# A change to a kernel

A Trainium2 kernel in raw Bass. Each change is traced through the code before it is run; then its result is given, and at the end why.

## The inputs

From the reference program:

~~~python
kernel_name = 'mk_decoder_preln_d4_seqx_r8_30cd80'
~~~

The reference program's inputs, by name, type and shape:

~~~text
x: float32 [8, 128, 256]
ctx_2048: float32 [8, 128, 256]
mask_BxS2_if1: int32 [8, 128]
mask_BxS2_bk0: bool [8, 128]
L0_attn_Wu: float32 [256, 256]
L0_attn_bu: float32 [256]
L0_attn_Wv: float32 [256, 256]
L0_attn_bv: float32 [256]
L0_attn_Wg1: float32 [64, 256]
L0_attn_bg1: float32 [64]
L0_attn_Wg2: float32 [256, 64]
L0_attn_bg2: float32 [256]
L0_attn_conv_w: float32 [256, 1, 3]
L0_attn_conv_b: float32 [256]
L0_xattn_w: float32 [256]
L0_xattn_u: float32 [256]
L0_ffn_router_w: float32 [32, 256]
L0_ffn_gate_w: float32 [32, 96, 256]
L0_ffn_up_w: float32 [32, 96, 256]
L0_ffn_down_w: float32 [32, 256, 96]
L1_attn_Wq: float32 [256, 256]
L1_attn_Wk: float32 [256, 64]
L1_attn_Wv: float32 [256, 64]
L1_attn_Wo: float32 [256, 256]
L1_xattn_wq: float32 [256, 2048]
L1_xattn_wk: float32 [256, 512]
L1_xattn_wv: float32 [256, 512]
L1_xattn_wo: float32 [2048, 256]
L1_xattn_wk_ctx: float32 [256, 512]
L1_xattn_wv_ctx: float32 [256, 512]
L1_xattn_q_norm_w: float32 [128]
L1_xattn_k_norm_w: float32 [128]
L1_ffn_gate_w: float32 [256, 8]
L1_ffn_gate_b: float32 [8]
L1_ffn_expert_w: float32 [8, 256, 256]
L1_ffn_expert_b: float32 [8, 256]
L2_attn_W_in: float32 [256, 1288]
L2_attn_conv_w: float32 [768, 4]
L2_attn_conv_b: float32 [768]
L2_attn_dt_bias: float32 [8]
L2_attn_A_log: float32 [8]
L2_attn_D_param: float32 [8]
L2_attn_norm_w: float32 [512]
L2_attn_W_out: float32 [512, 256]
L2_xattn_w_q: float32 [256, 256]
L2_xattn_w_k: float32 [64, 256]
L2_xattn_w_v: float32 [64, 256]
L2_xattn_w_o: float32 [256, 256]
L2_xattn_b_o: float32 [256]
L2_ffn_w_gate: float32 [1024, 256]
L2_ffn_w_up: float32 [1024, 256]
L2_ffn_w_down: float32 [256, 1024]
L3_attn_in_proj_w: float32 [2112, 256]
L3_attn_conv1d_weight: float32 [1536, 1, 4]
L3_attn_conv1d_bias: float32 [1536]
L3_attn_z_bias: float32 [512]
L3_attn_D: float32 [64]
L3_attn_out_proj_w: float32 [256, 512]
L3_ffn_Wr: float32 [16, 256]
L3_ffn_br: float32 [16]
L3_ffn_W1: float32 [1024, 256]
L3_ffn_W2: float32 [256, 1024]
~~~

## The kernel

This version passes the check below. Parts that the changes do not touch are left out, as marked.

~~~python
from contextlib import ExitStack
import numpy as np
import concourse.bass as bass
from concourse import mybir
P = 128
NB = 8
D = 256
N = NB * P
G = 512
BANKS = 8
NEG = -1e30
LOW, IMM = -3.0e38, -3.3e38
# ... lines 13 to 15 left out
F32 = mybir.dt.float32
BF16 = mybir.dt.bfloat16
CST = dict(ident=128, tri=128, strict=128, ones=128, causal=128, cos1=128, sin1=128,
           cosx=128, sinx=128, nf=512, first=128, blk=4)
VEC = dict(bu=2, bv=2, bg1=1, bg2=2, cw0=6, cb0=2, w=2, u=2, rw0=64, qn=1, kn=1, qns=1, kns=1,
           cw2=24, cb2=6, nw2=4, cw3=48, cb3=12, gate_b=8, dt_bias=8, A_log=8, D2=8, D3=64,
           br=16, z_bias=4, b_o=256, eps5=1, eps6=1, one=1, zero=1)
W_L0A = dict(WuT=512, WvT=512, g1T=128, g2T=256)
W_QUAD = dict(gate_up=4 * 384, down=3 * 256)
W_L1A = dict(q=512, qs=512, k=512, ks=512, v=128, o=512)
W_L1X = dict(q=4096, k=1024, v=1024, kc=1024, vc=1024, o=4096)
W_L1F = dict(gate=16, e=4096)
W_L2A = dict(inp=2 * 1288, out=1024)
W_L2X = dict(q=512, k=512, v=128, o=512)
W_L2F = dict(gate=2048, up=2048, down=2048)
W_L3A = dict(inp=2 * 2112, out=1024)
W_L3F = dict(r=32, w1=2048, w2=2048)
NE = 32
EI = 96
KV, XH = 4, 16
UNITS = NB * 8
ROUNDS = -(-UNITS // 3)
EXP_COLS = 640
QUADS = NE // 4
QUAD_COLS = sum(W_QUAD.values())
# ... lines 41 to 47 stand in the diff
ARENA_B = 12288
V_WINDOWS = sum(W_L1A.values())
def offsets(sizes):
    at, out = 0, {}
    for name, n in sizes.items():
        out[name] = (at, at + n)
        at += n
    return out, at
def plans():
    ln = [("ln", g, c) for g in range(2) for c in range(2)]
    out = [("o", bp) for bp in range(4)]
    p = {}
    guv = [[(k, rc, g) for g in range(2) for k in ("gate", "u", "v")] for rc in range(2)]
    p["l0a"] = ln + [("h", g) for g in range(2)] + guv[0] + [("ctx", g, c) for g in range(2) for c in range(2)] + guv[1] + out
    l = list(ln)
    for b in range(NB + 2):
        if b < NB:
            l += [("kc", b), ("vc", b)]
        if b >= 2:
            l += [("kt", b - 2)]
    p["l0x"] = l + out
    l = list(ln) + [("r",), ("rt",)] + [("acc", bp) for bp in range(4)]
    for m in range(CHUNKS):
        l += [(k, m, g) for g in range(2) for k in ("gate", "up")]
        l += [("wt",)] if m == 0 else []
# ... lines 73 to 192 left out
def build(nc, a, out):
    plan = plans()
    job_of, bank_of, use_of = banks(plan)
    with ExitStack() as ctx:
# ... lines 197 to 204 left out
        XN = sb("XN", NB * D)
# ... lines 206 to 232 left out
        down_done, side_by_side = sem("down_done"), sem("side_by_side")
        y_out = sem("y_out")
        ctx_w_in, kc_in, vc_in = sem("ctx_w_in"), [sem(f"kc_in{i}") for i in range(2)], [sem(f"vc_in{g}") for g in range(2)]
        parked = [sem(f"parked{i}") for i in range(3)]
        k_park = nc.dram_tensor("k_park", (NB, P, G), F32, kind="Internal").ap()
        v_park = nc.dram_tensor("v_park", (NB, P, G), F32, kind="Internal").ap()
        x_final = sem("x_final")
        class Handoff:
            def __init__(self, name):
                self.sem, self.given, self.taken = sem(name), 0, 0
            def give(self):
                self.given += 1
                return 1
            def next(self):
                self.taken += 1
                return self.taken
        act_to_pe, dve_to_pe = Handoff("act_to_pe"), Handoff("dve_to_pe")
        act_to_dve, dve_to_act = Handoff("act_to_dve"), Handoff("dve_to_act")
        dve_to_pool, pool_to_dve, pool_own = Handoff("dve_to_pool"), Handoff("pool_to_dve"), sem("pool_own")
        tables_ready, queries_out = sem("tables_ready"), Handoff("queries_out")
        halves_ready, steps_ready, rates_ready = sem("halves_ready"), sem("steps_ready"), sem("rates_ready")
        half_steps, turned, head_squares, head_roots = Handoff("half_steps"), Handoff("turned"), Handoff("head_squares"), Handoff("head_roots")
        to_turn, key_normed, key_rooted = Handoff("to_turn"), Handoff("key_normed"), Handoff("key_rooted")
        key_squares, key_roots, scaled_keys, to_park = Handoff("key_squares"), Handoff("key_roots"), Handoff("scaled_keys"), Handoff("to_park")
        weight_sums, weight_scales, weights_ready = sem("weight_sums"), sem("weight_scales"), sem("weights_ready")
# ... lines 258 to 264 stand in the diff
        def stepper(name):
            own, latest = Handoff(name), []
            def step(to=own):
                if isinstance(to, int):
                    latest[:] = [bank_free[bank_of[to]], use_of[to] + 1]
                else:
                    to.give()
                    latest[:] = [to.sem, to.given]
                return latest[0], 1
            return step, lambda: tuple(latest)
        dve_step, dve_last = stepper("dve_own")
        act_step, act_last = stepper("act_own")
        def bank(j, rows=P, cols=G):
            return PS[0:rows, bank_of[j] * G:bank_of[j] * G + cols]
        def full(j):
            return bank_full[bank_of[j]], use_of[j] + 1
        def freed(j):
            return bank_free[bank_of[j]], use_of[j] + 1
        block = ctx.enter_context(nc.Block())
        MAGIC = float(3 << 22)
        def r3(ap, b):
            return ap.rearrange("p (a b) -> p a b", b=b)
        def xt(c, lo, hi, T=None):
            return (T or XT)[:, c * N + lo:c * N + hi]
        sm = lambda lo, n: small[:, lo:lo + n]
# ... lines 290 to 294 left out
        def wk(lo, n, p0=0, p1=P):
            return work[p0:p1, lo:lo + n]
        def wkb(lo, n, p0=0, p1=P):
            return work[p0:p1, lo:lo + n // 2].bitcast(BF16)
# ... lines 299 to 303 left out
        parts, parts_t, pick = wkb(16384, NB * 96), wkb(16896, N, 0, 96), wkb(17408, 1024, 0, 96)
# ... lines 305 to 348 left out
        def l3a_step(n):
            return XN[:, (n % 4) * G:(n % 4 + 1) * G] if n % 4 < 2 else wk(15360 + (n % 4 - 2) * G, G)
# ... lines 351 to 354 left out
        def l2f_normed(g):
            return C[:, 0:1024] if g == 0 else XN[:, 1024:2048]
        def l2f_whole(g):
            return C[:, 1024:1536].bitcast(BF16) if g == 0 else wkb(8704, 1024)
        def l2f_xt(g):
            return C[:, 1536:2048].bitcast(BF16) if g == 0 else wkb(9216, 1024)
# ... lines 361 to 364 left out
        from_half = XN[:, 1024:2048]
        def l1x_p(u):
            return wk(16384, 1024) if u % 2 == 0 else XN[:, 0:1024]
        def l1x_pt(u):
            return wk(17408, 1024) if u % 2 == 0 else XN[:, 1024:2048]
# ... lines 370 to 446 left out
        def _(pool):
            both = WA[:, V_WINDOWS:V_WINDOWS + 2072 + 56]
            pool_steps = [1]
            nc.gpsimd.memset(sm(112, 4), -0.5).then_inc(pool_own, 1)
            pool.wait_ge(pool_own, 1)
            nc.gpsimd.memset(head_power, -0.5).then_inc(pool_own, 1)
            pool.wait_ge(pool_own, 2)
            pool_steps[0] += 1
            def roots():
                for g in range(2):
                    pool.wait_ge(dve_to_pool.sem, dve_to_pool.next())
                    var = r3(sm(64 + 8 * g, 8), 2)[:, :, 1]
                    nc.gpsimd.tensor_scalar(sm(116 + 4 * g, 4), var, 1e-5, None, ALU.add).then_inc(pool_own, 1)
                    pool_steps[0] += 1
                    pool.wait_ge(pool_own, pool_steps[0])
                    nc.gpsimd.tensor_tensor(sm(88 + 4 * g, 4), sm(116 + 4 * g, 4), sm(112, 4), ALU.pow).then_inc(pool_to_dve.sem, pool_to_dve.give())
# ... lines 463 to 481 left out
            for b in range(NB):
                pool.wait_ge(key_squares.sem, key_squares.next())
                nc.gpsimd.tensor_scalar(sm(320 + 4 * b, 4), sm(288 + 4 * b, 4), 1.0 / P, 1e-6, ALU.mult, ALU.add).then_inc(pool_own, 1)
                pool_steps[0] += 1
                pool.wait_ge(pool_own, pool_steps[0])
                nc.gpsimd.tensor_tensor(sm(352 + 4 * b, 4), sm(320 + 4 * b, 4), sm(112, 4), ALU.pow).then_inc(key_roots.sem, key_roots.give())
# ... lines 488 to 501 left out
            def turn(q, cos, sin):
# ... lines 503 to 505 left out
                nc.gpsimd.tensor_tensor(h(t, 0), h(q, 64), bc(sin, 64, 64), ALU.mult).then_inc(pool_own, 1)
                nc.gpsimd.tensor_tensor(h(t, 64), h(q, 0), bc(sin, 0, 64), ALU.mult).then_inc(pool_own, 1)
                pool_steps[0] += 2
                pool.wait_ge(pool_own, pool_steps[0])
                nc.gpsimd.tensor_tensor(q, q, bc(cos, 0, P), ALU.mult).then_inc(pool_own, 1)
                pool_steps[0] += 1
                pool.wait_ge(pool_own, pool_steps[0])
                nc.gpsimd.tensor_tensor(q, q, t, ALU.add).then_inc(pool_own, 1)
                pool_steps[0] += 1
                pool.wait_ge(pool_own, pool_steps[0])
            pool.wait_ge(wb_in, 16)
            pool.wait_ge(key_rooted.sem, key_rooted.next())
            for w in range(8):
# ... lines 519 to 527 left out
                if w == 0:
                    pool.sem_inc(turned.sem, turned.give())
                else:
                    nc.gpsimd.tensor_tensor(kk, kk, r3(l1x_root, P), ALU.mult).then_inc(turned.sem, turned.give())
                lo = w % 4 * 16
                pool.wait_ge(head_squares.sem, head_squares.next())
                nc.gpsimd.tensor_scalar(sm(768 + lo, 16), sm(768 + lo, 16), P * 1e-6, None, ALU.add).then_inc(pool_own, 1)
                pool_steps[0] += 1
                pool.wait_ge(pool_own, pool_steps[0])
                nc.gpsimd.tensor_tensor(sm(640 + lo, 16), sm(768 + lo, 16), head_power, ALU.pow).then_inc(head_roots.sem, head_roots.give())
# ... lines 538 to 546 left out
            for b in range(NB):
                pool.wait_ge(gate_squares.sem, gate_squares.next())
                nc.gpsimd.tensor_scalar(sm(144 + b, 1), sm(144 + b, 1), 1.0 / 512, 1e-5, ALU.mult, ALU.add).then_inc(pool_own, 1)
                pool_steps[0] += 1
                pool.wait_ge(pool_own, pool_steps[0])
                nc.gpsimd.tensor_tensor(sm(152 + b, 1), sm(144 + b, 1), sm(112, 1), ALU.pow).then_inc(gate_roots.sem, gate_roots.give())
# ... lines 553 to 555 left out
            for i, n in enumerate(("gate", "up", "down")):
                w = W(WB, W_L2F, n)
                for step in range(3):
                    if done:
                        pool.wait_ge(weights_ready, done)
                    if step == 0:
                        ins = nc.gpsimd.tensor_scalar(w, w, sm(139 + i, 1), MAGIC, ALU.mult, ALU.add)
                    elif step == 1:
                        ins = nc.gpsimd.tensor_scalar(w, w, MAGIC - 1.0, MAGIC + 1.0, ALU.max, ALU.min)
                    else:
                        ins = nc.gpsimd.tensor_scalar(wq[:, i * 2048:(i + 1) * 2048], w, MAGIC, None, ALU.subtract)
                    ins.then_inc(weights_ready, 1)
                    done += 1
            def next_step(ins):
                ins.then_inc(pool_own, 1)
                pool_steps[0] += 1
                pool.wait_ge(pool_own, pool_steps[0])
            for g in range(2):
                pool.wait_ge(dve_to_pool.sem, dve_to_pool.next())
                var, rstd, t = r3(sm(64 + 8 * g, 8), 2)[:, :, 1], sm(88 + 4 * g, 4), sm(116 + 4 * g, 4)
                next_step(nc.gpsimd.tensor_scalar(t, var, 1e-5, None, ALU.add))
                nc.gpsimd.tensor_tensor(rstd, t, sm(112, 4), ALU.pow).then_inc(pool_to_dve.sem, pool_to_dve.give())
                pool.wait_ge(pool_to_dve.sem, pool_to_dve.given)
                next_step(nc.gpsimd.tensor_tensor(t, var, rstd, ALU.mult))
                next_step(nc.gpsimd.tensor_tensor(t, t, rstd, ALU.mult))
                next_step(nc.gpsimd.tensor_scalar(t, t, 1e-6, None, ALU.add))
                nc.gpsimd.tensor_tensor(sm(152 + 4 * g, 4), t, sm(112, 4), ALU.pow).then_inc(rms_to_dve.sem, rms_to_dve.give())
            def hidden_rms(g):
                t = sm(116 + 4 * g, 4)
                pool.wait_ge(squares_to_pool.sem, 4 * g + 4)
                next_step(nc.gpsimd.tensor_scalar(t, sm(144 + 4 * g, 4), 1.0 / 1024, 1e-6, ALU.mult, ALU.add))
# ... lines 587 to 618 stand in the diff
                scale(b)
            roots()
            pool.wait_ge(halves_ready, 2)
            pool.wait_ge(steps_ready, 1)
            pool.wait_ge(*full(job_of["l3a", "ln", 1, 1]))
            for half in range(2):
                lo, other = 64 * half, 64 - 64 * half
                nc.gpsimd.tensor_copy(dt_exchanged[lo:lo + 64, :], wk(14336, 512, other, other + 64)).then_inc(halves_ready, 1)
                pool.wait_ge(halves_ready, 3 + half)
            for i in range(4):
                nc.gpsimd.memset(l3a_x(i), 0.0).then_inc(windows_zero, 1)
            for g in range(2):
                if g:
                    pool.wait_ge(*full(job_of["l3a", "yb", 0, 7]))
                for i in range(4):
                    lo = 14336 + (4 * g + i) * 64
                    nc.gpsimd.tensor_copy(r3(wk(10240 + i * G, G), 8), wk(lo, 64).unsqueeze(2).to_broadcast([P, 64, 8])).then_inc(rates_ready, 1)
                for u in range(32):
                    n = 32 * g + u
                    if n >= 4:
                        pool.wait_ge(*full(job_of["l3a", "seg", (n - 4) // 32, (n - 4) % 32]))
                    steps = dt_exchanged[:, n * 8:n * 8 + 8] if n % 2 else wk(14336 + n * 8, 8)
                    nc.gpsimd.tensor_tensor(r3(l3a_step(n), 64), steps.unsqueeze(2).to_broadcast([P, 8, 64]),
                                            tri_halves.unsqueeze(1).to_broadcast([P, 8, 64]), ALU.mult).then_inc(half_steps.sem, half_steps.give())
            for layer in ("l3x", "l3f"):
                roots()
        @block.tensor
        def _(pe):
# ... lines 647 to 668 left out
            def ln(layer, halves=(0, 1)):
                transposes(layer, "ln", XN, True, halves)
# ... lines 671 to 691 left out
            def quantised_transposes(layer, g):
                pe.wait_ge(whole_input.sem, whole_input.next())
                o = begin(layer, "qt", g).bitcast(BF16)
                for c in range(2):
                    for i in range(4):
                        ins = nc.tensor.transpose(o[:, c * G + i * P:c * G + (i + 1) * P], l2f_whole(g)[:, i * D + c * P:i * D + (c + 1) * P], identb[:, :])
                end(ins)
            def heads(layer, wo, pad):
                kbd = r3(wk(0, 8 * N), N)
                for key in heads_plan(SUMS_AT if layer == "l2x" else None):
# ... lines 702 to 709 left out
                    if key[0] == "s":
# ... lines 711 to 723 left out
                        for u, o in zip(units, os):
                            r, b, c = 32 * (u % 4), u // 8, u // 4 % 2
                            end(mm(r3(o, P), XN[r:r + 32, c * N + b * P:c * N + (b + 1) * P],
# ... lines 727 to 1019 left out
            for b in range(NB + 4):
                if b < NB:
                    pe.wait_ge(decay_steps.sem, decay_steps.next())
                    for hh in range(2):
                        o = begin("l2a", "seg", b, hh)
                        end(mm(o, cst("strict"), XN[:, (b % 2) * 1024 + hh * G:(b % 2) * 1024 + (hh + 1) * G], True, True))
# ... lines 1026 to 1056 left out
                        o = begin("l2x", n, c, g)
                        end(from_xt(o, P, g, lambda cc: w2(n, cc * D + c * P, cc * D + c * P + P), T))
            values("l2x", w2("v"), CT)
            pe.wait_ge(act_to_pe.sem, act_to_pe.next())
            pe.wait_ge(act_to_pe.sem, act_to_pe.next())
            for g in range(2):
                o = begin("l2x", "mask", g)
                for i in range(4):
                    ins = mm(o[:, i * P:(i + 1) * P], onesb[:, :], pad1[:, (4 * g + i) * P:(4 * g + i + 1) * P], True, True)
                end(ins)
            for g in range(2):
                pe.wait_ge(*freed(J("l2x", "mask", g)))
            heads("l2x", w2("o"), masks)
            pe.wait_ge(weights_ready, 9)
            for what, b in quantised_order():
                if what == "qt":
                    quantised_transposes("l2f", 1)
                if what == "in":
                    g, t = b // 4, b % 4 * P
                    for h in range(2):
                        for i, n in enumerate(("gate", "up")):
                            o = begin("l2f", n, b, h)
                            for c in range(2):
                                pe.wait_ge(*freed(J("l2f" if g else "l2x", "qt", g)))
                                ins = mm(o, l2f_xt(g)[:, c * G + t:c * G + t + P],
# ... lines 1082 to 1088 stand in the diff
                        ins = nc.tensor.transpose(o[:, m * P:(m + 1) * P], wkb(14336, 8192)[:, b * 1024 + m * P:b * 1024 + (m + 1) * P],
                                                  identb[:, :])
                    end(ins)
                if what == "o":
                    o = begin("l2f", "o", b)
                    pe.wait_ge(*freed(J("l2f", "ht", b)))
                    ht = XT[:, :].bitcast(BF16)
                    for m in range(8):
                        ins = mm(o[:, 0:D], ht[:, (b % 4) * 1024 + m * P:(b % 4) * 1024 + (m + 1) * P],
                                 wq[:, 4096 + m * D:4096 + (m + 1) * D], m == 0, m == 7)
                    end(ins)
            ln("l3a")
            pe.wait_ge(wa_in, 80)
            wi, wo = W(WA, W_L3A, "inp"), W(WA, W_L3A, "out")
            o = begin("l3a", "dt")
            need_xt("l3a", 0)
            need_xt("l3a", 1)
            for b in range(NB):
                for c in range(2):
                    ins = mm(o[:, b * 64:(b + 1) * 64], xt(c, b * P, (b + 1) * P), wi[:, c * 2112 + 2048:c * 2112 + 2112], c == 0, c == 1)
            end(ins)
            for g in range(2):
                for cc in range(12):
                    o = begin("l3a", "c", cc, g)
                    end(from_xt(o, P, g, lambda c: wi[:, c * 2112 + cc * P:c * 2112 + (cc + 1) * P]))
# ... lines 1114 to 1228 left out
            for k in range(2, 16 + 4):
                if k < 16:
                    hidden_units(*hidden_order()[k])
                if k == 5:
                    o = begin("l3f", "mt").bitcast(BF16)
                    pe.wait_ge(dve_to_pe.sem, dve_to_pe.next())
                    for b in range(NB):
                        ins = nc.tensor.transpose(o[0:16, b * P:(b + 1) * P], wkb(8192, 128)[:, b * 16:(b + 1) * 16], identb[:, :])
                    end(ins)
                for m, g in masks_at(k):
                    o = begin("l3f", "m", m, g)
                    pe.wait_ge(*freed(J("l3f", "mt")))
                    end(mm(o, wkb(8768, 1024, 0, 16)[:, 2 * m * 64:(2 * m + 2) * 64], wkb(8256, 1024, 0, 16)[:, g * G:(g + 1) * G], True, True))
# ... lines 1242 to 1250 left out
        def _(act):
# ... lines 1252 to 1263 left out
            def normalise(g):
                act.wait_ge(dve_to_act.sem, dve_to_act.next())
                for b in (4 * g + 1, 4 * g + 3):
                    f(XN[:, b * D:(b + 1) * D], X[:, b * D:(b + 1) * D], ACT.Identity,
                      bias=sm(80 + b, 1), scale=sm(88 + b, 1)).then_inc(*act_step(act_to_pe))
# ... lines 1269 to 1297 left out
            def evict_to(j, scale=None):
# ... lines 1299 to 1303 left out
                if scale is None:
                    f(ctx_out(n), bank(j), ACT.Copy).then_inc(*act_step(j))
                else:
                    f(ctx_out(n), bank(j), ACT.Copy, scale=scale).then_inc(*act_step(j))
                act.wait_ge(*act_last())
                act.sem_inc(to_park.sem, to_park.give())
            for b in range(NB + 2):
# ... lines 1311 to 1318 left out
                if 1 <= b <= NB:
# ... lines 1320 to 1322 left out
                    for kv in range(KV):
                        f(ctx_keys(x)[:, kv * P:(kv + 1) * P], bank(j)[:, kv * P:(kv + 1) * P], ACT.Copy,
                          scale=sm(352 + 4 * x + kv, 1)).then_inc(*act_step(*([scaled_keys] if kv == KV - 1 else [])))
# ... lines 1326 to 1343 left out
                    f(parts_t, bank(j, 96).bitcast(BF16), ACT.Copy).then_inc(*act_step(j))
                for q in range(QUADS):
                    if m == max(0, 3 * q - 1):
                        for g in range(2):
                            j = J("l0f", "wr", q, g)
                            act.wait_ge(*full(j))
                            if q >= 2 and g == 0:
                                act.wait_ge(dve_to_act.sem, dve_to_act.next())
                            f(l0f_w(q)[:, g * G:(g + 1) * G], bank(j), ACT.Copy).then_inc(*act_step(j))
            def values(layer):
                j = J(layer, "v")
                act.wait_ge(windows_zero, 1 if layer == "l1a" else 2)
                act.wait_ge(*full(j))
                f(ones_window[:, 24:32], cst("ones")[:, 0:8], ACT.Copy).then_inc(*act_step())
                act.wait_ge(*act_last())
                f(r3(v_windows[:, 24:24 + 2048], 32)[:, :, 0:8], r3(bank(j), 8), ACT.Copy).then_inc(*act_step(act_to_pe))
                act.wait_ge(*act_last())
                act.sem_inc(bank_free[bank_of[j]], 1)
            def block_keys(layer, c, g, src, *to):
                for i in range(4):
                    f(wk((4 * c + i) * N + g * G, G), src, ACT.Copy, scale=cst("blk")[:, i:i + 1]).then_inc(*act_step(*(to if i == 3 else ())))
            def input_norm(g):
                act.wait_ge(input_roots.sem, input_roots.next())
                for i in range(4):
                    b = 4 * g + i
# ... lines 1369 to 1375 stand in the diff
                act.wait_ge(*full(j))
                f(l2f_xt(g), bank(j).bitcast(BF16), ACT.Copy).then_inc(*act_step(j))
            def heads(layer):
                for key in heads_plan(SUMS_AT if layer == "l2x" else None):
                    if key[0] == "ws":
                        continue
                    if key[0] == "qt":
                        quantised_evac("l2x", 0)
                        continue
                    if layer == "l2x" and key[0] == "s" and key[1] == QUANT_AT[0]:
                        input_norm(0)
                    if layer == "l2x" and key[0] == "s" and key[1] == QUANT_AT[3]:
                        input_whole(0)
                    u, j = key[1], J(layer, *key)
                    if layer == "l2x" and key[0] == "s" and key[1] in (3, 9, 15):
                        i = (key[1] - 3) // 6
                        act.wait_ge(wb_in, 48)
                        if i:
                            act.wait_ge(weight_sums, i)
                        f(WB[:, 9216:9216 + 2048], W(WB, W_L2F, ("gate", "up", "down")[i]), ACT.Abs, accum_out=sm(128 + i, 1)).then_inc(weight_sums, 1)
                    if key[0] == "s":
                        act.wait_ge(dve_to_act.sem, dve_to_act.next())
                        if u >= 8:
                            act.wait_ge(*full(J(layer, "t", u - 8)))
                        for h in range(4):
# ... lines 1401 to 1427 left out
            act.sem_inc(act_to_pe.sem, act_to_pe.give())
            heads("l1a")
            ln("l1x")
            for t in range(-4, 34):
                w, r = t // 4 + 1, t % 4
                if 0 <= t < 32:
                    for s_ in range(2):
# ... lines 1435 to 1438 left out
                        for i in range(2):
                            q = 2 * s_ + i
                            f(l1x_p(t)[:, q * D:(q + 1) * D], bank(j)[:, i * D:(i + 1) * D], ACT.Exp,
                              bias=sm(704 + (t % 4) * 16 + 4 + q, 1), scale=sm(640 + (t // 4 % 4) * 16 + r * 4 + q, 1),
# ... lines 1443 to 1445 left out
                if w < 8:
# ... lines 1447 to 1457 left out
                    if r == sums_of_keys_at(w):
                        j = J("l1x", "k2", w)
                        act.wait_ge(*full(j))
                        f(l1x_root, bank(j), ACT.Sqrt, bias=vec("eps6"), scale=1.0 / P).then_inc(*act_step(key_normed))
# ... lines 1462 to 1502 left out
            for n in range(32):
# ... lines 1504 to 1506 left out
                for i in range(2):
                    f(t[:, i * D:(i + 1) * D], t[:, i * D:(i + 1) * D], ACT.Relu,
                      scale=wk(5376, 64)[:, (2 * bp + i) * 8 + e:(2 * bp + i) * 8 + e + 1]).then_inc(*act_step(*([act_to_dve] if i else [])))
# ... lines 1510 to 1513 left out
            def own_tap(j, dst, tap, bias):
                act.wait_ge(*full(j))
                f(dst, bank(j), ACT.Identity, scale=tap, bias=bias).then_inc(*act_step(act_to_dve))
            def softplus(lo, n, rates=None):
# ... lines 1518 to 1520 left out
                f(wk(lo + n, n), wk(lo + n, n), ACT.Exp, scale=-1.0).then_inc(*act_step())
# ... lines 1522 to 1566 left out
            for c in range(2):
                for g in range(2):
                    j = J("l2x", "q", c, g)
                    act.wait_ge(*full(j))
                    f(XN[:, c * N + g * G:c * N + (g + 1) * G], bank(j), ACT.Copy, scale=float(8 ** -0.5)).then_inc(*act_step(j))
# ... lines 1572 to 1575 left out
            act.sem_inc(act_to_pe.sem, act_to_pe.give())
            heads("l2x")
            def gates(b):
                for h in range(2):
# ... lines 1580 to 1582 left out
                        act.wait_ge(*freed(J("l2f", "up", b - 2, h)))
                    if h == 0 and b % 4 == 0:
                        act.wait_ge(input_scales.sem, input_scales.next())
                    f(l2f_gate(b)[:, h * G:(h + 1) * G], bank(j), ACT.Silu, scale=sm(184 + b, 1)).then_inc(*act_step(act_to_dve))
            squared = []
            def squares(b):
                for h in range(2):
                    act.wait_ge(*freed(J("l2f", "up", b, h)))
                if b >= 2:
                    act.wait_ge(*squared[b - 2])
                f(wk(11264 if b % 2 == 0 else 13312, 1024), wk(b * 1024, 1024), ACT.Square,
                  accum_out=sm(144 + b, 1)).then_inc(*act_step(squares_to_pool))
                squared.append(act_last())
            def whole(b):
                act.wait_ge(scaled_hidden.sem, scaled_hidden.next())
                f(wkb(14336, 8192)[:, b * 1024:(b + 1) * 1024], wk(b * 1024, 1024), ACT.Identity, bias=less_magic).then_inc(*act_step(whole_by_act))
            def hidden_evac(b):
                j = J("l2f", "ht", b)
                act.wait_ge(*full(j))
                if b >= 4:
                    act.wait_ge(*full(J("l2f", "o", b - 4)))
                f(XT[:, :].bitcast(BF16)[:, (b % 4) * 1024:(b % 4 + 1) * 1024], bank(j).bitcast(BF16), ACT.Copy).then_inc(*act_step(j))
            gates(0)
            gates(1)
            squares(0)
# ... lines 1608 to 1615 stand in the diff
            squares(4)
            whole(0)
# ... lines 1618 to 1626 stand in the diff
            f(h4, h4, ACT.Identity, scale=sm(168 + 4, 1), bias=plus_magic).then_inc(*act_step())
            act.wait_ge(*act_last())
            f(wkb(14336, 8192)[:, 4 * 1024:5 * 1024], h4, ACT.Identity, bias=less_magic).then_inc(*act_step(whole_by_act))
            whole(5)
            hidden_evac(4)
            whole(6)
            whole(7)
            hidden_evac(6)
            ln("l3a")
            softplus(13312, 512)
            for g in range(2):
                for cc in range(13):
                    if cc < 12:
                        own_tap(J("l3a", "c", cc, g), wk(cc * G, G), vec("cw3", cc * 4 + 3), vec("cb3", cc))
                    if cc >= 1:
                        act.wait_ge(dve_to_act.sem, dve_to_act.next())
                        t = wk((cc - 1) * G, G)
                        f(t, t, ACT.Silu).then_inc(*act_step(*([act_to_pe] if cc == 12 else [])))
                for cc in range(4):
                    j = J("l3a", "z", 4 * g + cc)
                    act.wait_ge(*full(j))
                    f(wk(8192 + cc * G, G), bank(j), ACT.Silu, bias=vec("z_bias", cc)).then_inc(*act_step(j))
                j = J("l3a", "ea", g)
                act.wait_ge(*full(j))
                f(to_end, bank(j, 64, 256), ACT.Exp).then_inc(*act_step(j))
# ... lines 1652 to 1676 left out
            for g in range(2):
                act.wait_ge(dve_to_act.sem, dve_to_act.next())
                f(wk(g * G, G), wk(g * G, G), ACT.Exp, scale=1.0 / 16).then_inc(*act_step(act_to_dve))
                act.wait_ge(*act_last())
                act.sem_inc(act_to_pe.sem, act_to_pe.give())
# ... lines 1682 to 1691 left out
            for k, (m, g) in enumerate(hidden_order()):
# ... lines 1693 to 1697 left out
                if k == 5:
                    j = J("l3f", "mt")
                    act.wait_ge(*full(j))
                    f(wkb(8256, 1024, 0, 16), bank(j, 16).bitcast(BF16), ACT.Copy).then_inc(*act_step(j))
        @block.vector
        def _(dve):
# ... lines 1704 to 1712 left out
            def roots(g, *to):
                mean = r3(sm(64 + 8 * g, 8), 2)[:, :, 0]
                dve.wait_ge(pool_to_dve.sem, pool_to_dve.next())
                v.scalar_tensor_tensor(sm(80 + 4 * g, 4), mean, -1.0, sm(88 + 4 * g, 4), ALU.mult, ALU.mult).then_inc(*dve_step(*to))
            def normalise(b, *to):
                v.tensor_scalar(XN[:, b * D:(b + 1) * D], X[:, b * D:(b + 1) * D],
                                sm(64 + 2 * b, 1), sm(88 + b, 1), ALU.subtract, ALU.mult).then_inc(*dve_step(*to))
# ... lines 1720 to 1741 left out
            v.memset(less_magic, -MAGIC).then_inc(*dve_step())
            v.memset(plus_magic, MAGIC).then_inc(*dve_step())
# ... lines 1744 to 1806 left out
            v.scalar_tensor_tensor(sm(134, 2), vec("u"), 0.0, sm(132, 2), ALU.min, ALU.subtract).then_inc(*dve_step())
# ... lines 1808 to 1854 left out
            def softmax_top(j, n, k, wt, bias=None):
# ... lines 1856 to 1859 left out
                v.tensor_tensor(r3(lg, n), r3(bank(j, P, NB * n), n),
                                sm(96, NB).unsqueeze(2).to_broadcast([P, NB, n]), ALU.subtract).then_inc(*dve_step(dve_to_act))
# ... lines 1862 to 1888 left out
            for part in range(1, 3):
                rest = wk(5632, NB * NE)
                v.tensor_tensor(r3(rest, NE), r3(wt if part == 1 else rest, NE), r3(parts, 96)[:, :, 32 * part - 32:32 * part], ALU.subtract).then_inc(*dve_step())
# ... lines 1892 to 1894 left out
            for m in range(CHUNKS):
# ... lines 1896 to 1911 left out
                if m % 3 == 2 and q + 2 < QUADS:
                    dve.wait_ge(*dve_last())
                    dve.sem_inc(dve_to_act.sem, dve_to_act.give())
# ... lines 1915 to 1935 left out
            def dequant(g, at, i, *to):
                v.tensor_scalar(sm(at + 4 * g, 4), sm(160 + 4 * g, 4), 1.0 / 127.0, wm[:, i:i + 1], ALU.mult, ALU.mult).then_inc(*dve_step(*to))
            def quantise_input(g, step):
                normed = l2f_normed(g)
# ... lines 1940 to 1942 left out
                    else:
                        dve.wait_ge(pool_to_dve.sem, pool_to_dve.next())
                        for b in range(4, NB):
                            normalise(b)
                if step == 1:
                    if g == 0:
                        dve.wait_ge(input_normed.sem, input_normed.next())
                    v.tensor_reduce(sm(160 + 4 * g, 4), r3(normed, D), AX.X, ALU.max, apply_absolute_value=True).then_inc(*dve_step())
                    activation_scales(g)
                    dequant(g, 184, 0)
                    dequant(g, 192, 1, input_scales)
                if step == 2:
                    for i in range(4):
                        xb = normed[:, i * D:(i + 1) * D]
                        v.tensor_scalar(xb, xb, sm(168 + 4 * g + i, 1), MAGIC, ALU.mult, ALU.add).then_inc(*dve_step(*([scaled_input] if i == 3 and g == 0 else [])))
                dve.wait_ge(*dve_last())
            def products(b):
                for h in range(2):
                    dve.wait_ge(act_to_dve.sem, act_to_dve.next())
                    dve.sem_inc(bank_free[bank_of[J("l2f", "gate", b, h)]], 1)
                    j = J("l2f", "up", b, h)
                    dve.wait_ge(*full(j))
                    v.scalar_tensor_tensor(wk(b * 1024 + h * G, G), bank(j), sm(192 + b, 1), l2f_gate(b)[:, h * G:(h + 1) * G],
                                           ALU.mult, ALU.mult).then_inc(*dve_step(j))
            def maxima(b):
# ... lines 1968 to 1973 stand in the diff
                dve.sem_inc(hidden_scales.sem, hidden_scales.give())
                dequant(g, 200, 2)
                dve.wait_ge(*dve_last())
            def hidden_evac(b):
                j = J("l2f", "ht", b)
                dve.wait_ge(*full(j))
                if b >= 4:
                    dve.wait_ge(*full(J("l2f", "o", b - 4)))
                v.tensor_copy(XT[:, :].bitcast(BF16)[:, (b % 4) * 1024:(b % 4 + 1) * 1024], bank(j).bitcast(BF16)).then_inc(*dve_step(j))
            def heads(layer):
                for key in heads_plan(SUMS_AT if layer == "l2x" else None):
                    if key[0] == "qt":
                        continue
                    if key[0] == "s":
                        u = key[1]
                        if layer == "l2x" and u in QUANT_AT:
                            quantise_input(0, QUANT_AT.index(u))
                        j = J(layer, "s", u)
                        dve.wait_ge(*full(j))
                        if u >= 8:
                            dve.wait_ge(*freed(J(layer, "s", u - 8)))
                        v.tensor_reduce(sm(704 + (u % 8) * 4, 4), r3(bank(j), P), AX.X, ALU.max, negate=True).then_inc(*dve_step(dve_to_act))
                    elif key[0] == "t":
                        u = key[1]
                        j = J(layer, "t", u)
# ... lines 1999 to 2032 left out
            for g in range(2):
# ... lines 2034 to 2043 left out
                for c in range(2):
                    scale = float(8 ** -0.5)
                    dst = XN[:, c * N + g * G:c * N + (g + 1) * G]
                    j = J("l1a", "qs", c, g)
                    dve.wait_ge(*full(j))
                    v.scalar_tensor_tensor(r3(t, P), r3(bank(j), P), scale, tb(cst("sin1")), ALU.mult, ALU.mult).then_inc(*dve_step(j))
                    j = J("l1a", "q", c, g)
                    v.scalar_tensor_tensor(r3(dst, P), r3(bank(j), P), scale, tb(cst("cos1")), ALU.mult, ALU.mult).then_inc(*dve_step(j))
# ... lines 2052 to 2185 left out
            for g in range(2):
                for cc in range(6):
                    if (g, cc) == (1, 2):
# ... lines 2189 to 2192 left out
                        dve.sem_inc(dve_to_act.sem, dve_to_act.give())
# ... lines 2194 to 2205 left out
            for b in range(NB + 5):
                if b < NB:
                    if b >= 2:
                        dve.wait_ge(*full(J("l2a", "seg", b - 2, 1)))
                    v.tensor_tensor(r3(XN[:, (b % 2) * 1024:(b % 2 + 1) * 1024], P), b8(am[:, b * 8:(b + 1) * 8], P),
# ... lines 2211 to 2228 left out
                if 2 <= b < NB + 2:
# ... lines 2230 to 2238 left out
                    dve.sem_inc(dve_to_act.sem, dve_to_act.give())
                    dve.wait_ge(*dve_last())
                if b >= 5:
                    dve.wait_ge(gate_roots.sem, gate_roots.next())
                    scaled_residual("l2a", b - 5, 152)
            dve.wait_ge(*dve_last())
            ln("l2x")
            v.tensor_tensor(r3(X[:, :], D), r3(X[:, :], D), vec("b_o").unsqueeze(1).to_broadcast([P, NB, D]), ALU.add).then_inc(*dve_step())
            dve.wait_ge(*dve_last())
            for g in range(2):
                j = J("l2x", "mask", g)
                dve.wait_ge(*full(j))
                v.tensor_tensor(r3(masks[:, g * G:(g + 1) * G], P), r3(bank(j), P), cst("causal").unsqueeze(1).to_broadcast([P, 4, P]),
                                ALU.add).then_inc(*dve_step(j))
            heads("l2x")
            products(0)
            quantise_input(1, 0)
            products(1)
            quantise_input(1, 1)
            products(2)
            products(3)
            for b in range(4):
                maxima(b)
            products(4)
            hidden_factors(0)
            products(5)
            maxima(4)
# ... lines 2266 to 2274 stand in the diff
            scaled_residual("l2f", 1, 200)
            scaled_residual("l2f", 2, 200)
            scaled_residual("l2f", 3, 200)
            hidden_evac(5)
            scaled_residual("l2f", 4, 200)
            hidden_evac(7)
            for b in range(5, NB):
                scaled_residual("l2f", b, 200)
            dve.wait_ge(*dve_last())
            ln("l3a")
            raw, dt, rx = wk(13312, 512), wk(14336, 512), wk(14848, 512)
            j = J("l3a", "dt")
            dve.wait_ge(*full(j))
            v.tensor_copy(raw, bank(j)).then_inc(*dve_step(dve_to_act))
            dve.wait_ge(*dve_last())
            dve.sem_inc(bank_free[bank_of[j]], 1)
            dve.wait_ge(*dve_last())
            dve.wait_ge(act_to_dve.sem, act_to_dve.next())
            v.scalar_tensor_tensor(dt, raw, 0.0, wk(13824, 512), ALU.max, ALU.add).then_inc(*dve_step())
            dve.wait_ge(*dve_last())
            v.reciprocal(rx, dt).then_inc(*dve_step())
            dve.wait_ge(*dve_last())
            v.tensor_tensor(r3(rx, 64), r3(rx, 64), vec("D3").unsqueeze(1).to_broadcast([P, NB, 64]), ALU.mult).then_inc(*dve_step())
            dve.wait_ge(*dve_last())
            v.tensor_scalar(dt, dt, -1.0, None, ALU.mult).then_inc(*dve_step())
            dve.wait_ge(*dve_last())
            dve.sem_inc(steps_ready, 1)
            for g in range(2):
# ... lines 2303 to 2306 left out
                for i in range(4):
                    b = 4 * g + i
                    xb = bank(J("l3a", "x", b))
                    v.tensor_tensor(r3(wk(i * G, G), 8), r3(xb, 8), b8(rx[:, b * 64:(b + 1) * 64], 8), ALU.mult).then_inc(*dve_step())
                    v.tensor_tensor(r3(l3a_xa(i), 8), r3(xb[0:64, :], 8),
                                    to_end[:, i * 64:(i + 1) * 64].unsqueeze(2).to_broadcast([64, 64, 8]), ALU.mult).then_inc(*dve_step(dve_to_act))
                dve.wait_ge(*dve_last())
                dve.sem_inc(dve_to_pe.sem, dve_to_pe.give())
# ... lines 2315 to 2370 left out
            for g in range(2):
# ... lines 2372 to 2375 left out
                v.tensor_tensor(r3(wk(g * G, G), P), r3(bank(j), P), b8(sm(128 + 4 * g, 4), P), ALU.subtract).then_inc(*dve_step(dve_to_act))
# ... lines 2377 to 2409 left out
            v.tensor_tensor(r3(lg, 16), r3(lg, 16), b8(sm(128, 8), 16), ALU.subtract).then_inc(*dve_step(dve_to_act))
# ... lines 2411 to 2419 left out
            v.tensor_copy(r3(wkb(8768, 1024, 0, 16), 64), cst("ident", 0, 16)[:, 0:16].unsqueeze(2).to_broadcast([16, 16, 64])).then_inc(*dve_step())
            v.tensor_scalar(r3(wkb(8192, 128), 16), r3(vals, width)[:, :, 0:16], IMM, None, ALU.is_equal).then_inc(*dve_step(dve_to_pe))
# ... lines 2422 to 2515 left out
~~~

## The check

Each version is built for the chip and then run in the instruction-level simulator with its race detector on. The run must end, and the outputs must be finite and agree with the reference within bounds. A version can fail by a data race, a semaphore race, a deadlock, NaN or inf, wrong values, a read of memory that it has not written, or a refusal by the build. The simulator fills memory that was never written with NaN and refuses most reads of bytes that still belong to an earlier tile.

## Change 1, to the kernel above

~~~diff
--- before.py
+++ after.py
@@ -41,7 +41,7 @@
 QUAD_SLOTS = 4
 CHUNKS = 3 * QUADS
 L1F_NORM = 21
-POOL_WHOLE = (1, 2, 3)
+DVE_WHOLE = (2, 3)
 QUANT_AT = (54, 57, 60, 63)
 SUMS_AT = 7
 ARENA_A = 5632
@@ -258,7 +258,8 @@
         gate_squares, gate_roots = Handoff("gate_squares"), Handoff("gate_roots")
         squares_to_pool, rms_to_dve = Handoff("squares_to_pool"), Handoff("rms_to_dve")
         input_scales, scaled_hidden = Handoff("input_scales"), Handoff("scaled_hidden")
-        whole_by_pool, whole_by_act = Handoff("whole_by_pool"), Handoff("whole_by_act")
+        whole_by_dve, whole_by_act, scaled_for_dve = Handoff("whole_by_dve"), Handoff("whole_by_act"), Handoff("scaled_for_dve")
+        scaled_second = Handoff("scaled_second")
         input_normed, scaled_input, whole_input = Handoff("input_normed"), Handoff("scaled_input"), Handoff("whole_input")
         input_roots, hidden_scales = Handoff("input_roots"), Handoff("hidden_scales")
         decay_steps, decayed_scores, gated_y = Handoff("decay_steps"), Handoff("decayed_scores"), Handoff("gated_y")
@@ -587,32 +588,12 @@
                 nc.gpsimd.tensor_tensor(sm(152 + 4 * g, 4), t, sm(112, 4), ALU.pow).then_inc(rms_to_dve.sem, rms_to_dve.give())
             def scale(b):
                 h = wk(b * 1024, 1024)
-                ins = nc.gpsimd.tensor_scalar(h, h, sm(168 + b, 1), MAGIC, ALU.mult, ALU.add)
-                if b in POOL_WHOLE:
-                    next_step(ins)
-                else:
-                    ins.then_inc(scaled_hidden.sem, scaled_hidden.give())
-            def whole(b):
-                nc.gpsimd.tensor_scalar(wkb(14336, 8192)[:, b * 1024:(b + 1) * 1024], wk(b * 1024, 1024), MAGIC, None,
-                                        ALU.subtract).then_inc(whole_by_pool.sem, whole_by_pool.give())
-            pool.wait_ge(input_scales.sem, 2)
-            for b in range(4, NB):
-                xb = XN[:, b * D:(b + 1) * D]
-                ins = nc.gpsimd.tensor_scalar(xb, xb, sm(168 + b, 1), MAGIC, ALU.mult, ALU.add)
-                if b < NB - 1:
-                    ins.then_inc(pool_own, 1)
-                    pool_steps[0] += 1
-            next_step(ins)
-            nc.gpsimd.tensor_scalar(l2f_whole(1), l2f_normed(1), MAGIC, None, ALU.subtract).then_inc(whole_input.sem, whole_input.give())
+                to = scaled_for_dve if b in DVE_WHOLE else scaled_hidden
+                nc.gpsimd.tensor_scalar(h, h, sm(168 + b, 1), MAGIC, ALU.mult, ALU.add).then_inc(to.sem, to.give())
             hidden_rms(0)
             pool.wait_ge(hidden_scales.sem, hidden_scales.next())
-            scale(0)
-            scale(1)
-            whole(1)
-            scale(2)
-            whole(2)
-            scale(3)
-            whole(3)
+            for b in range(4):
+                scale(b)
             hidden_rms(1)
             pool.wait_ge(hidden_scales.sem, hidden_scales.next())
             for b in range(5, NB):
@@ -1082,7 +1063,7 @@
                                          wq[:, i * 2048 + c * 1024 + h * G:i * 2048 + c * 1024 + (h + 1) * G], c == 0, c == 1)
                             end(ins)
                 if what == "ht":
-                    whole = whole_by_pool if b in POOL_WHOLE else whole_by_act
+                    whole = whole_by_dve if b in DVE_WHOLE else whole_by_act
                     pe.wait_ge(whole.sem, whole.next())
                     o = begin("l2f", "ht", b).bitcast(BF16)
                     for m in range(8):
@@ -1369,7 +1350,8 @@
                     f(l2f_normed(g)[:, i * D:(i + 1) * D], X[:, b * D:(b + 1) * D], ACT.Identity,
                       bias=sm(80 + b, 1), scale=sm(88 + b, 1)).then_inc(*act_step(*([input_normed] if i == 3 else [])))
             def input_whole(g):
-                act.wait_ge(scaled_input.sem, scaled_input.next())
+                scaled = scaled_second if g else scaled_input
+                act.wait_ge(scaled.sem, scaled.next())
                 f(l2f_whole(g), l2f_normed(g), ACT.Identity, bias=less_magic).then_inc(*act_step(whole_input))
             def quantised_evac(layer, g):
                 j = J(layer, "qt", g)
@@ -1608,8 +1590,9 @@
             gates(2)
             squares(1)
             gates(3)
+            input_whole(1)
+            squares(2)
             quantised_evac("l2f", 1)
-            squares(2)
             squares(3)
             gates(4)
             gates(5)
@@ -1618,9 +1601,11 @@
             gates(6)
             hidden_evac(0)
             gates(7)
+            whole(1)
             squares(5)
             squares(6)
             squares(7)
+            hidden_evac(1)
             hidden_evac(2)
             h4 = wk(4 * 1024, 1024)
             act.wait_ge(hidden_scales.sem, 2)
@@ -1968,6 +1953,9 @@
                 for h in range(2):
                     dve.wait_ge(*freed(J("l2f", "up", b, h)))
                 v.tensor_reduce(sm(160 + b, 1), wk(b * 1024, 1024), AX.X, ALU.max, apply_absolute_value=True).then_inc(*dve_step())
+            def hidden_whole(b):
+                dve.wait_ge(scaled_for_dve.sem, scaled_for_dve.next())
+                v.tensor_scalar(wkb(14336, 8192)[:, b * 1024:(b + 1) * 1024], wk(b * 1024, 1024), MAGIC, None, ALU.subtract).then_inc(*dve_step(whole_by_dve))
             def hidden_factors(g):
                 activation_scales(g)
                 dve.wait_ge(*dve_last())
@@ -2266,9 +2254,10 @@
             products(6)
             maxima(5)
             products(7)
+            hidden_whole(2)
             maxima(6)
             maxima(7)
-            hidden_evac(1)
+            hidden_whole(3)
             scaled_residual("l2f", 0, 200)
             hidden_factors(1)
             hidden_evac(3)
~~~

### Trace

1. Hunks in order.
   - Constants: `POOL_WHOLE = (1, 2, 3)` becomes `DVE_WHOLE = (2, 3)`.
   - Semaphores: `whole_by_pool` becomes `whole_by_dve`; `scaled_for_dve` and `scaled_second` are new.
   - Pool: `scale(b)` always hands off, to `scaled_for_dve` or `scaled_hidden`. `whole(b)` is removed, and so are the wait on `input_scales.sem` at 2, the loop scaling XN blocks 4 to 7, and the write of `l2f_whole(1)` that incremented `whole_input`.
   - PE: the wait before "ht" selects `whole_by_dve` for b 2 and 3.
   - ACT `input_whole(g)`: it waits on `scaled_second` for g = 1.
   - ACT order: `input_whole(1)` is added after `gates(3)`, and `squares(2)` moves ahead of `quantised_evac("l2f", 1)`.
   - ACT order, later: `whole(1)` and `hidden_evac(1)` are added.
   - DVE: `hidden_whole(b)` is defined.
   - DVE order: `hidden_whole(2)` and `hidden_whole(3)` are added, and `hidden_evac(1)` is removed.

2. Hidden-block handoffs. Pool now runs scale(0) to scale(3). Blocks 0 and 1 give `scaled_hidden` 1 and 2; blocks 2 and 3 give `scaled_for_dve` 1 and 2. The later range 5 to 7 gives `scaled_hidden` 3, 4, 5. ACT runs whole(0), whole(1), whole(5), whole(6), whole(7), taking 1 to 5 in the same block order. DVE takes 1 and 2 for blocks 2 and 3. The counts agree: each wait threshold has a matching increment in this part.

3. "ht" on PE. `whole_by_act` receives block 0, block 1, block 4 (by `h4`), then 5, 6, 7. `whole_by_dve` receives blocks 2 and 3. If `quantised_order()` takes blocks in ascending order, these match; its body is left out. The evacuations stay one per bank: ACT does 0, 1, 2, 4, 6 and DVE does 3, 5, 7. Block 1 moved from DVE to ACT and is not evacuated twice.

4. Legality of the new DVE instruction. `v.tensor_scalar(wkb(14336, 8192)..., wk(b * 1024, 1024), MAGIC, None, ALU.subtract)` has one fp32 input from SBUF and a bf16 output in SBUF. The destination is the same slice the Pool version wrote, and the input was written by Pool's `scale(b)`, ordered by `scaled_for_dve`. The Trainium skill's VectorE page allows a single-source op from SBUF to SBUF; the operands do not overlap, since 4096 columns from 14336 lie above 8 * 1024. This place closes.

5. Second half of the quantised input. Pool formerly did both stages for g = 1:
   - `nc.gpsimd.tensor_scalar(xb, xb, sm(168 + b, 1), MAGIC, ALU.mult, ALU.add)` for b 4 to 7;
   - `nc.gpsimd.tensor_scalar(l2f_whole(1), l2f_normed(1), MAGIC, None, ALU.subtract)` with the increment of `whole_input`.

   The second stage now belongs to ACT's `input_whole(1)`. Question: who does the first stage and gives `scaled_second`?

6. The candidate is DVE's `quantise_input(1, 2)`. In `quantise_input`, step 2 attaches `dve_step(*([scaled_input] if i == 3 and g == 0 else []))`. With g = 1 and i = 3 the list is empty, so the instruction increments only `dve_own`. Even if step 2 were called for g = 1, it would not raise `scaled_second`.

7. The calls. The DVE sequence after `heads("l2x")` is products(0), `quantise_input(1, 0)`, products(1), `quantise_input(1, 1)`, products(2), products(3), then maxima(0) to maxima(3). No `quantise_input(1, 2)` stands there, and no hunk adds one. In `heads`, only `quantise_input(0, ...)` is called. So the scaling of XN blocks 4 to 7 has no author either.

8. Could a left-out line give it? `scaled_second` is created by this diff, and its only other appearance is `scaled = scaled_second if g else scaled_input`. A line the change does not touch ran in the passing version, where that name did not exist. So the semaphore has zero increments.

9. The wait by hand. ACT issues gates(0), gates(1), squares(0), then gates(2), squares(1), gates(3), then `input_whole(1)`. There `scaled.next()` returns 1, and ACT executes `act.wait_ge(scaled_second.sem, 1)` with the value at 0. The earlier call `input_whole(0)` took `scaled_input` at 1 and is satisfied by DVE's step 2 for g = 0, so ACT does reach this point. The wait is on ACT's own stream, so everything after it on ACT stays unissued.

10. Effect on the other engines.
    - PE: `quantised_transposes("l2f", 1)` takes the next `whole_input`. The first trip took 1, so it needs 2; only ACT's `input_whole(1)` would raise it. PE stops.
    - Pool: `hidden_rms(0)` waits for `squares_to_pool` at 4. ACT has issued squares(0) and squares(1), so the value stays at 2. Pool stops.
    - DVE: products(0) to products(3) can finish from gates(0) to gates(3). maxima(0) to maxima(3) depend on the "up" banks being freed by DVE's own products, so they finish too. products(4) waits on `act_to_dve` from gates(4), which is not issued. DVE stops.

    All four are blocked with nothing pending.

11. Does a race come before the stop? Up to that point ACT, DVE and PE run their former order. On Pool only work was removed. The relocated `squares(2)`, `whole(1)`, `hidden_evac(1)` and both `hidden_whole` calls lie behind the blocked waits. The dropped wait `pool.wait_ge(input_scales.sem, 2)` guarded reads of scales 172 to 175 that are also gone; what follows on Pool is guarded by `squares_to_pool` and `hidden_scales`. No new unordered pair is reached.

12. Weighing. The handoffs of the hidden blocks are consistent and the new operands are legal. The certain fault, on every schedule, is the wait on `scaled_second` that nothing increments; the missing scaling behind it would give wrong values only if execution got past the wait. The forecast is that ACT hangs in `input_whole(1)` and the run does not end.

Verdict before the run: it deadlocks (chance of passing: 2 in 100).

### Result

The version deadlocked.

~~~text
DeadlockException: Deadlock detected!
simulate(): machine quiescent with 18 timeline(s) still parked — deadlock:
  core 0 I-11609: parked on SemWait { wait: SyncWait { sync_type: semaphore, id: 178, ant_name: Some("scaled_second"), wait_mode: sem_ge_imm, wait_value: Some(1), wait_reg: None }, receive_overhead_ns: 8 }
  core 0 I-15142: parked on SemWait { wait: SyncWait { sync_type: semaphore, id: 145, ant_name: Some("act_to_dve"), wait_mode: sem_ge_imm, wait_value: Some(132), wait_reg: None }, receive_overhead_ns: 11 }
  core 0 I-178: parked on SemWait { wait: SyncWait { sync_type: semaphore, id: 105, ant_name: Some("bank_full5"), wait_mode: sem_ge_imm, wait_value: Some(133), wait_reg: None }, receive_overhead_ns: 0 }
  core 0 I-6393: parked on SemWait { wait: SyncWait { sync_type: semaphore, id: 181, ant_name: Some("whole_input"), wait_mode: sem_ge_imm, wait_value: Some(2), wait_reg: None }, receive_overhead_ns: 12 }
  core 0 I-767: parked on SemWait { wait: SyncWait { sync_type: semaphore, id: 171, ant_name: Some("squares_to_pool"), wait_mode: sem_ge_imm, wait_value: Some(4), wait_reg: None }, receive_overhead_ns: 35 }
[cut]
~~~

## Trying a fix

Steps 8 and 9 found this: `scaled_second` is awaited at 1 and never incremented. Steps 10's stops match `whole_input` 2, `squares_to_pool` 4 and `act_to_dve` 132. Pool must again scale XN blocks 4 to 7, then signal; its old wait on `input_scales` already orders that work.

~~~diff
--- before.py
+++ after.py
@@ -591,4 +591,13 @@
                 to = scaled_for_dve if b in DVE_WHOLE else scaled_hidden
                 nc.gpsimd.tensor_scalar(h, h, sm(168 + b, 1), MAGIC, ALU.mult, ALU.add).then_inc(to.sem, to.give())
+            pool.wait_ge(input_scales.sem, 2)
+            for b in range(4, NB):
+                xb = XN[:, b * D:(b + 1) * D]
+                ins = nc.gpsimd.tensor_scalar(xb, xb, sm(168 + b, 1), MAGIC, ALU.mult, ALU.add)
+                if b < NB - 1:
+                    ins.then_inc(pool_own, 1)
+                    pool_steps[0] += 1
+            next_step(ins)
+            pool.sem_inc(scaled_second.sem, scaled_second.give())
             hidden_rms(0)
             pool.wait_ge(hidden_scales.sem, hidden_scales.next())
~~~

Pool scales all four blocks, waits for its own four increments, and raises `scaled_second` to 1. ACT can then round the half and raise `whole_input` to 2. The message shows ACT past `gates(3)`, so PE does not need this half earlier. The remaining risk is the place of "ht" blocks 1 to 3 in `quantised_order()`, which is left out: ACT now runs `whole(1)` after `gates(7)`. That risk looks moderate. Chance of passing: 82 in 100.

The patched version passed the check.

The run confirms that `scaled_second` now has a giver and that ACT's `whole(1)` after `gates(7)` makes no deadlock; the patched version was not run on a chip. The patch cures the fault and keeps rounding on ACT. It puts back on Pool the scaling of the second half, which the change had taken off it. "Pool must again scale" is too strong: DVE could scale and signal as well. The `quantised_order()` risk was named as left out.

## Why change 1 failed

Rule, from the code: a wait on a semaphore passes only if its increments bring it to the count awaited. Before the change, Pool's own `next_step(ins)` ordered the scaling of the second half before its rounding, and the rounding itself raised `whole_input`, so no signal between engines was needed from the scaling to the rounding. Moving the rounding to ACT made one necessary.

A chip would hang too (not run): the Trainium skill's page "Debugging Trainium Hangs" lists unsatisfiable semaphore waits as a cause.

The trace in hindsight. The forecast was right, by the true cause. Steps 6 to 9 decided it, and they hold. The message bears out the PE and Pool waits of step 10, and its `act_to_dve` wait fits DVE; the `bank_full5` park was not foreseen. Step 3 rested on the left-out `quantised_order()` and said so; the patched version's pass agrees with its handoffs. The missing scaling of step 12 came back in the patched version together with the signal.

To carry over. When a change removes a producer block on one engine and points its consumer on another engine at a new semaphore, find the line that does the removed work and gives that semaphore, and count its increments against the wait.
